# A change to a kernel

A Trainium2 kernel in raw Bass. Each change is traced through the code before it is run; then its result is given, and at the end why.

## The inputs

From the reference program:

~~~python
kernel_name = 'mk_lm_tower_d2_tok_ids768_r4_d96c30'
~~~

The reference program's inputs, by name, type and shape:

~~~text
x: int32 [16, 256]
L0_tok_embedding: float32 [8000, 192]
L0_tok_pos_enc: float32 [256, 192]
L0_tok_ln_g: float32 [4, 192]
L0_tok_ln_b: float32 [4, 192]
L0_tok_Win: float32 [4, 384, 192]
L0_tok_b_in: float32 [4, 384]
L0_tok_convw: float32 [4, 192, 4]
L0_tok_convb: float32 [4, 192]
L0_tok_Wd: float32 [4, 192, 192]
L0_tok_bd: float32 [4, 192]
L0_tok_WB: float32 [4, 192, 192]
L0_tok_bB: float32 [4, 192]
L0_tok_WC: float32 [4, 192, 192]
L0_tok_bC: float32 [4, 192]
L0_tok_Wout: float32 [4, 192, 192]
L0_tok_bout: float32 [4, 192]
L0_attn_Wq: float32 [192, 768]
L0_attn_Wk: float32 [192, 768]
L0_attn_Wv: float32 [192, 384]
L0_attn_Wg: float32 [192, 384]
L0_attn_Wo: float32 [384, 192]
L0_attn_gn_weight: float32 [384]
L0_attn_gn_bias: float32 [384]
L0_ffn_slots: float32 [64, 192]
L0_ffn_scale: float32 [64]
L0_ffn_fc1_weight: float32 [64, 192, 768]
L0_ffn_fc1_bias: float32 [64, 768]
L0_ffn_fc2_weight: float32 [64, 768, 192]
L0_ffn_fc2_bias: float32 [64, 192]
L0_ffn_norm_weight: float32 [192]
L1_attn_qkv_w: float32 [576, 192]
L1_attn_qkv_b: float32 [576]
L1_attn_qkv_B: float32 [576, 192]
L1_attn_proj_w: float32 [192, 192]
L1_attn_proj_b: float32 [192]
L1_attn_proj_B: float32 [192, 192]
L1_ffn_fc1_w: float32 [768, 192]
L1_ffn_fc1_b: float32 [768]
L1_ffn_fc2_w: float32 [192, 768]
L1_ffn_fc2_b: float32 [192]
L1_ffn_gate_pair: float32 [6, 2, 192]
L1_ffn_atom_in_w: float32 [5, 768, 192]
L1_ffn_atom_in_b: float32 [5, 768]
L1_ffn_atom_out_w: float32 [5, 192, 768]
L1_ffn_atom_out_b: float32 [5, 192]
L1_ffn_balance_bias: float32 [6, 2]
~~~

## The kernel

This version passes the check below. Parts that the changes do not touch are left out, as marked.

~~~python
from contextlib import ExitStack
import concourse.bass as bass
import numpy as np
from concourse import mybir
F32 = mybir.dt.float32
I32 = mybir.dt.int32
ALU = mybir.AluOpType
ACT = mybir.ActivationFunctionType
AX_X = mybir.AxisListType.X
P = 128
B, S, D = 16, 256, 192
V = 8000
L = 4
TAPS = 4
HD = D // 2
TILES = B * S // P
GT = 4
NG = TILES // GT
GB = 2
N = GT * P
EPS = 1e-5
NVEC = 26
V_G, V_BT, V_BU, V_BV, V_CW, V_CB, V_BD, V_BB, V_BC = 0, 2, 4, 6, 8, 16, 18, 20, 22
# ... lines 24 to 28 left out
SLOTS, FF = 64, 768
FC = FF // P
RING = 4
H1, HD1 = 12, 16
# ... lines 33 to 35 left out
QT = HD
TH = QT // HD1
QC = H1 // TH
NCLS, NATOMS = 6, 5
CT_N = NCLS * B
def build(nc, A, out, slot_out):
    ctx = ExitStack()
    with ctx:
# ... lines 44 to 47 left out
        banks = ctx.enter_context(nc.psum_tensor("banks", [P, 8, 512], F32))
        X = sb("X", [P, TILES, D])
# ... lines 50 to 53 left out
        ident = sb("ident", [P, P])
# ... lines 55 to 62 left out
        hT = sb("hT", [HD, 2, N])
# ... lines 64 to 130 left out
        b2 = cw(SLOTS, D)
        slT = sb("slT", [HD, 2, SLOTS])
# ... lines 133 to 136 left out
        ca = carve(arena, 0)
        CT = ca(SLOTS, B * S)
        YT = ca(HD, 2, SLOTS, B)
        xw = [ca(P, GT, D) for _ in range(2)]
        tokn = ca(P, GT, D)
# ... lines 142 to 150 left out
        cmx = ca(P, GT)
        Cl = ca(P, GT, SLOTS)
        csum = ca(P, GT)
        crec = ca(P, GT)
        eT = ca(P, GT, SLOTS)
        yv = ca(SLOTS, GB, D)
        ca = carve(arena, B * S + 2 * SLOTS * B)
        y2all = ca(SLOTS, B, D)
        ys = [ca(HD, 2, B) for _ in range(2)]
        hraw = [ca(B, FF) for _ in range(2)]
# ... lines 161 to 168 stand in the diff
        wp1 = aw(HD, 2, D)
        qkb = aw(QT, 2 * QC)
        vb1 = aw(P, D)
        pb1 = aw(P, D)
        assert 2 * 2 * QC * QT + 4 * D + 2 * QC + 2 * D <= 3200
        da = carve(arena, 0)
        qkT = [[da(QT, N) for _ in range(2 * QC)] for _ in range(2)]
        va = [da(P, GT, H1 // 2, 3, HD1) for _ in range(2)]
        pT = [da(P, HG, 2, S) for _ in range(2)]
        probs = [da(P, HG, 2, S) for _ in range(2)]
# ... lines 179 to 231 left out
        s_tr = sem("transposed_in_psum")
        s_hT = sem("hT_evacuated")
# ... lines 234 to 249 left out
        s_qkp = sem("qk_in_psum")
# ... lines 251 to 275 left out
        s_tokn = sem("unit_tokens_ready")
        s_lt = sem("logits_in_psum")
        s_mx = sem("dispatch_max_ready")
        s_nmx = sem("dispatch_max_negated")
        s_E = sem("dispatch_exp_ready")
        s_cmx = sem("combine_max_ready")
        s_sub = sem("combine_shifted")
# ... lines 283 to 306 left out
        s_cp = sem("combine_operands_copied")
        s_y2 = sem("slot_outputs_ready")
        s_co = sem("mixture_out_in_psum")
# ... lines 310 to 313 left out
        s_jp = sem("shared_bank_filled")
        s_je = sem("shared_bank_emptied")
# ... lines 316 to 348 left out
        def wait(eng, s_, v):
            if not isinstance(v, int) or v > 0:
                eng.wait_ge(s_, v)
        def ln_stats(dve, q, t0, mul=1.0, add=EPS):
# ... lines 353 to 359 left out
            dve.tensor_scalar(vare[:, :], mv[:, :, 1], mul, add, ALU.mult, ALU.add).then_inc(s_var, 1)
# ... lines 361 to 363 left out
        def ln_apply(dve, q, t0, free=None):
            dve.wait_ge(s_rstd, q + 1)
            dve.wait_ge(*(free or (s_tr, q * 2)))
# ... lines 367 to 369 left out
        def transpose_group(pe, q, tq=None):
            pe.wait_ge(s_xn, (q + 1) * GT)
            pe.wait_ge(s_hT, (q if tq is None else tq) * 2)
            for k in range(2):
                for i in range(GT):
                    ins = pe.transpose(banks[0:HD, k, i * P:(i + 1) * P], xn[:, i, k * HD:(k + 1) * HD], ident[:, :])
                ins.then_inc(s_tr, 1)
# ... lines 377 to 381 left out
        NT = L * NG
# ... lines 383 to 401 left out
        Q_MIX = NT + NG
        AW = 6 * 16
        Q_ATT = Q_MIX + NG
        JOBS_FIRST = 2 + 2 * QC + GT + 2
# ... lines 406 to 413 left out
        def group_jobs(first, more, more2):
            jobs = {}
            for u in range(UN):
                if more and u % 2 == 0:
                    jobs[u, 0] = ("qk", u // 2)
                if more and u in (1, 5):
                    jobs[u, 0] = ("v", u // 4 * 2)
                    jobs[u, 1] = ("v", u // 4 * 2 + 1)
                if u == 3 and not first:
                    jobs[u, 1] = ("proj", 1)
                if u == 6:
                    jobs[u, 1] = ("proj", 0)
                if more2 and u == UN - 1:
# ... lines 427 to 432 stand in the diff
            body(0, 0, JOBS_FIRST, group_jobs(True, True, True))
            with eng.Fori(0, (NG - 4) // 2) as k:
                body(2 * k + 1, 1, base(2 * k + 1), group_jobs(False, True, True))
                body(2 * k + 2, 0, base(2 * k + 2), group_jobs(False, True, True))
            body(NG - 3, 1, base(NG - 3), group_jobs(False, True, True))
            body(NG - 2, 0, base(NG - 2), group_jobs(False, True, False))
            body(NG - 1, 1, base(NG - 1) - 2, group_jobs(False, False, False))
        JOBS_TAIL = JOBS_FIRST + JOBS * (NG - 1) - 1 - 2 + 2
        def run_mix(body):
            def run(eng):
                body(0, 0, True, False)
                with eng.Fori(0, (NG - 2) // 2) as k:
                    body(2 * k + 1, 1, True, True)
                    body(2 * k + 2, 0, True, True)
                body(NG - 1, 1, True, True)
                body(NG, 0, False, True)
            return run
        def more(i):
            return not isinstance(i, int) or i < NG - 1
        def run_slots(eng, body):
            for r in range(RING):
                body(r, r, 0)
            with eng.Fori(1, SLOTS // RING) as k:
# ... lines 456 to 465 stand in the diff
            for dst, name in ((slots, "slots"), (slot_scale, "slot_scale")):
                sp.dma_start(dst, A[name]).then_inc(s_sw, 16)
            sp.dma_start(vec[:, :, 0:V_NBD], A["vec"]).then_inc(s_vec, 16)
            sp.dma_start(win, A["win"][0]).then_inc(s_win, 16)
            sp.dma_start(pos[:, :, :], A["pos"]).then_inc(s_pos, 16)
            sp.dma_start(boutb, A["bout"].rearrange("(o l) d -> o l d", o=1).broadcast_to((P, L, D))).then_inc(s_vec, 16)
# ... lines 472 to 479 left out
            sp.dma_start(normw, A["normw"].rearrange("(o d) -> o d", o=1).broadcast_to((P, D))).then_inc(s_cw, 16)
# ... lines 481 to 493 left out
            for dst, name in ((vb1, "vb1"), (pb1, "pb1")):
                sp.dma_start(dst, A[name].rearrange("(o d) -> o d", o=1).broadcast_to((P, D))).then_inc(s_aw, 16)
# ... lines 496 to 499 left out
            sp.dma_start(b2f, A["b2f"].rearrange("(o d) -> o d", o=1).broadcast_to((P, D))).then_inc(s_fw, 16)
# ... lines 501 to 512 left out
            sp.dma_start(y2all, slot_out).then_inc(s_y2a, 16)
# ... lines 514 to 517 left out
            sp.wait_ge(s_je, JOBS_TAIL + 1)
# ... lines 519 to 521 left out
            with sp.Fori(0, NG) as g:
                sp.wait_ge(s_eres, 2 * g + 2)
                for t in range(GT):
                    lo = NCLS if t % 2 == 0 else 0
                    sp.dma_start(rows_out[lo:, bass.ds(g * GT + t, 1), :],
                                 X[lo:, bass.ds(g * GT + t, 1), :]).then_inc(s_out, 16)
# ... lines 528 to 532 left out
        def _(pool):
            pool.memset(ident[:, :], 0.0).then_inc(s_const, 1)
# ... lines 535 to 537 left out
            pool.affine_select(out=own_rows[:, :], in_=own_rows[:, :], compare_op=ALU.is_ge, fill=0.0, base=0,
                               pattern=[[-HD1, TH]], channel_multiplier=1).then_inc(s_const, 1)
            pool.wait_ge(s_const, 4)
            pool.affine_select(out=own_rows[:, :], in_=own_rows[:, :], compare_op=ALU.is_ge, fill=0.0, base=HD1 - 1,
                               pattern=[[HD1, TH]], channel_multiplier=-1).then_inc(s_const, 1)
# ... lines 543 to 555 left out
            def step(j, par, on):
                if 2 in on:
                    pool.wait_ge(s_hc, j - 1)
                    wait(pool, s_yp, j - 2)
                    pool.tensor_tensor(hsum, hc[:, 0, :], hc[:, 1, :], ALU.add).then_inc(s_hsum, 1)
                if isinstance(j, int) and j + 4 < NG:
                    gather(j + 4)
                if -2 in on:
# ... lines 564 to 570 left out
                    pool.tensor_tensor(xg, xg, bb, ALU.add).then_inc(s_bout, 1)
            run_tok(pool, step)
            def ret(g, cur, prev):
                if cur:
                    for h in range(H0):
                        for w in range(2):
                            n = 12 * g + 2 * h + w
                            pool.wait_ge(s_rot, 3 * n + 3)
                            pool.tensor_tensor(qk[w][h % 2], qk[w][h % 2], swp[w], ALU.add).then_inc(s_radd, 1)
# ... lines 580 to 595 left out
            def add_bias(g, q0, bias, done):
                pool.wait_ge(s_xn, GT * (q0 + g + 1))
                xg = X[:, bass.ds(g * GT, GT), :]
                pool.tensor_tensor(xg, xg, bias.rearrange("p (o d) -> p o d", o=1).broadcast_to((P, GT, D)),
                                   ALU.add).then_inc(done, 1)
            def separate_keys(U, u, par, keys_out):
                b, c = u // QG, u % QG
                first = c * HG % TH
                pool.wait_ge(s_je, keys_out)
                wait(pool, s_p1, HG * (U - 1))
                k = qkT[par][QC + c * HG // TH][:, b * S:(b + 1) * S]
                pool.tensor_tensor(kd[u % 2], k.rearrange("p (o s) -> p o s", o=1).broadcast_to((QT, HG, S)),
                                   own_rows[:, first:first + HG].rearrange("p (h o) -> p h o", o=1)
                                   .broadcast_to((QT, HG, S)), ALU.mult).then_inc(s_kd, 1)
# ... lines 610 to 643 left out
        def _(dve):
# ... lines 645 to 647 left out
            dve.tensor_tensor(tok_fix[:, :], tok_neg[:, :], tok_i[:, :], ALU.add).then_inc(s_fix, 1)
# ... lines 649 to 663 left out
            def scan_part(j):
# ... lines 665 to 671 left out
                dve.tensor_tensor_scan(hs.rearrange("p k n -> p (k n)"), dec.rearrange("p k n -> p (k n)"),
                                       inp.rearrange("p k n -> p (k n)"), 0.0, ALU.mult, ALU.add).then_inc(s_scan, 1)
# ... lines 674 to 677 left out
            def conv_part(j, par):
# ... lines 679 to 685 left out
                for k in range(2):
                    dve.tensor_scalar(ucv[k], u[:, k, :, 3:3 + S], col(V_CW + 2 * 3 + k), col(V_CB + k),
                                      ALU.mult, ALU.add).then_inc(s_conv, 1)
                for n, tap in enumerate((2, 1, 0)):
                    for k in range(2):
                        dve.wait_ge(s_conv, 8 * j + 2 * n + k + 1)
                        dve.scalar_tensor_tensor(ucv[k], u[:, k, :, tap:tap + S], col(V_CW + 2 * tap + k), ucv[k],
                                                 ALU.mult, ALU.add).then_inc(s_conv, 1)
            def residual_part(j):
# ... lines 695 to 699 left out
                for i in range(GT):
                    xt = X[:, bass.ds(j % NG * GT + i, 1), :].rearrange("p a d -> p (a d)")
                    dve.scalar_tensor_tensor(xt, banks[:, 2 + i // 2, (i % 2) * D:(i % 2 + 1) * D],
                                             ysum[:, i:i + 1], xt,
                                             ALU.mult, ALU.add).then_inc(s_res, 1)
            def step(j, par, on):
# ... lines 706 to 711 left out
                if -2 in on:
                    q = j + 2
                    if isinstance(q, int) and q < NG:
                        dve.wait_ge(s_gath[q], 16 * GT)
                        for b in range(GB):
                            xb = X[:, q * GT + 2 * b:q * GT + 2 * b + 2, :]
                            dve.tensor_tensor(xb, xb, pos[:, :, :], ALU.add).then_inc(s_emb, 1)
                        dve.wait_ge(s_emb, (q + 1) * GB)
# ... lines 720 to 724 left out
            def rotary(g, h, w):
# ... lines 726 to 729 left out
                dve.wait_ge(s_qkp, n + 1)
# ... lines 731 to 750 left out
            def gn_stats(g):
# ... lines 752 to 763 left out
                dve.tensor_tensor(gmv[:, :, 1], gmv[:, :, 1], gmsq, ALU.add).then_inc(s_gn, 1)
            def gn_var(g):
# ... lines 766 to 771 left out
                dve.scalar_tensor_tensor(gvar, gs[:, :, 1], EPS, gmsq, ALU.add, ALU.subtract).then_inc(s_gn, 1)
            def gn_apply(g):
# ... lines 774 to 786 left out
                for c in range(NCH):
                    for b in range(GB):
                        n = 2 * c + b
                        dve.tensor_scalar(ng[:, c, b * S:(b + 1) * S], oT[:, c, b * S:(b + 1) * S], gsc[:, n:n + 1],
                                          gbi[:, n:n + 1], ALU.mult, ALU.add).then_inc(s_gn, 1)
# ... lines 792 to 794 left out
            def ret_residual(g):
                dve.wait_ge(s_rop, g + 1)
                for i in range(2):
                    xt = X[:, bass.ds(g * GT + 2 * i, 2), :]
                    dve.tensor_tensor(xt, banks[:, i, 0:2 * D].rearrange("p (t d) -> p t d", t=2), xt,
                                      ALU.add).then_inc(s_rres, 1)
# ... lines 801 to 825 left out
            def shift_logits(g):
                dve.wait_ge(s_lt, 2 * g + 1)
                dve.reduce_max(mx, banks[0:SLOTS, 2, :].rearrange("p (b t) -> p b t", b=GB), AX_X).then_inc(s_mx, 1)
                dve.wait_ge(s_mx, g + 1)
                wait(dve, s_E, 2 * g)
                dve.tensor_scalar(nmx, mx, -1.0, None, ALU.mult).then_inc(s_nmx, 1)
                dve.wait_ge(s_lt, 2 * g + 2)
# ... lines 833 to 836 left out
                dve.tensor_tensor(Cl, lg, per_tile(cmx, SLOTS), ALU.subtract).then_inc(s_sub, 1)
# ... lines 838 to 841 left out
            def weighted_norm(i, par):
# ... lines 843 to 845 left out
                for t in range(GT):
                    xt = X[:, bass.ds(i * GT + t, 1), :].rearrange("p a d -> p (a d)")
# ... lines 848 to 862 left out
            def unit_tokens(i, par):
                dve.wait_ge(s_rn, i + 1)
                dve.wait_ge(s_tr, 2 * (Q_MIX + i))
                for t in range(GT):
                    dve.tensor_scalar(tokn[:, t, :], xw[par][:, t, :], rn[:, t:t + 1], None, ALU.mult).then_inc(s_tokn, 1)
# ... lines 868 to 895 left out
            def bias_fc1(n, r):
                dve.wait_ge(s_ht, n + 1)
                wait(dve, s_gl, n - 1)
                dve.tensor_tensor(hb[r % 2].rearrange("p (c b) -> p c b", c=FC),
                                  banks[:, 4 + r % 2, 0:FC * B].rearrange("p (c b) -> p c b", c=FC),
                                  b1[:, bass.ds(n, 1), :].rearrange("p o c -> p c o").broadcast_to((P, FC, B)),
                                  ALU.add).then_inc(s_hb, 1)
            def slot(n, r, k):
                if not isinstance(n, int) or n >= 1:
                    bias_fc1(n - 1, (r - 1) % RING)
                dve.wait_ge(s_fc1, n + 1)
                wait(dve, s_ht, n - 1)
                dve.tensor_copy(hraw[r % 2], banks[0:B, 2 * (r % 2):2 * (r % 2) + 2, :].rearrange("p a n -> p (a n)")
# ... lines 909 to 933 stand in the diff
            def norm_apply(g, *free):
                ln_apply(dve, Q_ATT + g, g * GT, free)
            def att_residual(g, b, n):
                job_wait(n)
                dve.wait_ge(s_pb, g + 1)
                xt = X[:, bass.ds(g * GT + 2 * b, 2), :]
                dve.tensor_tensor(xt, banks[:, 6, 0:2 * D].rearrange("p (t d) -> p t d", t=2), xt,
                                  ALU.add).then_inc(s_je, 1)
# ... lines 942 to 945 left out
            def att(g, par, base, jobs):
                for u in range(UN):
# ... lines 948 to 967 left out
                    if u == 2 and (UN - 1, 1) in jobs:
                        norm_stats(g + 2)
                    if u == 4 and (UN - 1, 1) in jobs:
                        norm_apply(g + 2, s_jp, base)
            dve.wait_ge(s_cres, 2 * NG)
            for v in va:
                dve.memset(v[:, :, :, 1, :], 0.0).then_inc(s_da, 1)
            norm_stats(0)
# ... lines 976 to 986 stand in the diff
            def ffn_norm(g):
                ln_stats(dve, Q_FFN + g, g * GT)
                if isinstance(g, int) and g == 0:
                    ln_apply(dve, Q_FFN, 0, (s_jp, JOBS_TAIL))
                else:
                    ln_apply(dve, Q_FFN + g, g * GT, (s_tr, 2 * (Q_ATT + g)))
# ... lines 993 to 1027 left out
            def class_out():
                for a in range(NATOMS):
# ... lines 1030 to 1032 left out
                    for k in range(2):
                        dve.tensor_scalar(classes(cand[1 - role][:, k, :], which),
                                          banks[0:HD, 6 + a % 2, k * w:(k + 1) * w].rearrange("p (n b) -> p n b", b=B),
                                          atom_b2[:, a, k:k + 1], None, ALU.add).then_inc(s_cand, 1)
                for r in range(2):
                    dve.wait_ge(s_candT, 1)
                    wait(dve, s_fin, r)
                    dve.scalar_tensor_tensor(fin[r], banks[0:CT_N, 7, r * D:(r + 1) * D], pick[:, r:r + 1],
                                             fin[0] if r else cls_x, ALU.mult, ALU.add).then_inc(s_fin, 1)
            def ffn(g, par, cur, prev):
                if cur and not (isinstance(g, int) and g == NG - 1):
                    ffn_norm(g + 1)
                if prev:
                    dve.wait_ge(s_f2, g)
                    dve.wait_ge(s_b2f, g)
                    for i in range(2):
                        xt = X[:, bass.ds((g - 1) * GT + 2 * i, 2), :]
                        dve.tensor_tensor(xt, banks[:, 6 + i, 0:2 * D].rearrange("p (t d) -> p t d", t=2), xt,
                                          ALU.add).then_inc(s_eres, 1)
# ... lines 1052 to 1056 left out
            dve.wait_ge(s_je, JOBS_TAIL + 1)
# ... lines 1058 to 1061 left out
        def _(act):
# ... lines 1063 to 1065 left out
            act.activation(slT[:, :, :], banks[0:HD, 0, 0:2 * SLOTS].rearrange("p (k s) -> p k s", k=2),
                           ACT.Identity).then_inc(s_slT, 1)
# ... lines 1068 to 1071 left out
            def step(j, par, on):
                if 0 in on:
                    if not isinstance(j, int) or j >= 2:
                        act.wait_ge(s_conv, 8 * (j - 1))
                    for k in range(2):
                        act.wait_ge(s_uvp, 4 * j + k + 1)
                        act.activation(upad[par][:, k, :, TAPS - 1:],
                                       banks[0:HD, 4 + k, :].rearrange("p (b t) -> p b t", b=GB),
                                       ACT.Identity, bias=col(j // NG, V_BU + k), scale=1.0).then_inc(s_uve, 1)
                    if not isinstance(j, int) or j >= 2:
                        act.wait_ge(s_wop, j - 1)
                    for k in range(2):
                        act.wait_ge(s_uvp, 4 * j + k + 3)
                        act.activation(sv[par][:, k, :], banks[0:HD, 6 + k, :], ACT.Sigmoid,
                                       bias=col(j // NG, V_BV + k), scale=1.0).then_inc(s_uve, 1)
                if -1 in on:
                    q = j + 1
                    act.wait_ge(s_uvp, 4 * q)
                    for k in range(2):
                        act.wait_ge(s_tr, 2 * q + k + 1)
                        act.activation(hT[:, k, :], banks[0:HD, k, :], ACT.Identity,
                                       bias=col(q // NG, V_BT + k), scale=col(q // NG, V_G + k)).then_inc(s_hT, 1)
                if 1 in on:
                    q = j - 1
                    for n, (dst, c, free) in enumerate(((dec, V_NBD, s_scan), (Bs, V_BB, s_inp), (Cs, V_BC, s_hc))):
                        act.wait_ge(free, q)
                        for k in range(2):
                            act.wait_ge(s_zp, 6 * q + 2 * n + k + 1)
                            act.activation(dst[:, k, :], banks[0:HD, 4 + (2 * n + k) % 4, :],
                                           ACT.Sigmoid if n == 0 else ACT.Identity,
                                           bias=col(q // NG, c + k), scale=-1.0 if n == 0 else 1.0).then_inc(s_ze, 1)
            run_tok(act, step)
            def plain_hT(q, free, value):
                act.wait_ge(free, value)
                for k in range(2):
                    act.wait_ge(s_tr, 2 * q + k + 1)
                    act.activation(hT[:, k, :], banks[0:HD, k, :], ACT.Identity).then_inc(s_hT, 1)
            def ret(g, cur, prev):
# ... lines 1110 to 1112 left out
                for i in range(GT):
                    act.wait_ge(s_vgp, 7 * g + i + 1)
                    act.activation(vt[:, i, :], banks[:, 4, 0:HV], ACT.Identity).then_inc(s_vge, 1)
                act.wait_ge(s_ng, g)
                for c in range(NCH):
                    act.wait_ge(s_vgp, 7 * g + GT + c + 1)
                    act.activation(gate[:, c, :], banks[:, 4, :], ACT.Silu).then_inc(s_vge, 1)
                    if c != 1:
                        act.wait_ge(s_pv, H0 * g + (2 if c == 0 else 4))
                        act.activation(oT[:, c // 2, :], banks[:, 5, :], ACT.Identity).then_inc(s_oT, 1)
# ... lines 1123 to 1125 left out
                act.activation(oT[:, 2, :], banks[:, 5, :], ACT.Identity).then_inc(s_oT, 1)
            plain_hT(NT, s_uvp, 4 * NT)
            act.wait_ge(s_res, TOK_DONE)
            run_groups(act, ret)
            def squares(i, par):
                act.wait_ge(s_xw, i + 1)
                wait(act, s_n2c, i)
                wait(act, s_n2, GT * i)
                for t in range(GT):
# ... lines 1135 to 1145 stand in the diff
                    wait(act, s_yv, 2 * g)
                    for b in range(GB):
                        act.activation(E_[:, b * S:(b + 1) * S], banks[0:SLOTS, 2, b * S:(b + 1) * S], ACT.Exp,
# ... lines 1149 to 1167 stand in the diff
            def copy_input(n, r):
                wait(act, s_fc1, n - 1)
                act.activation(ys[r % 2], YT[:, :, bass.ds(n, 1), :].rearrange("p k o b -> p k (o b)"),
                               ACT.Identity).then_inc(s_ys, 1)
            def finish_slot(n, r, k):
# ... lines 1173 to 1178 left out
                act.activation(fo[:, r, :], banks[0:B, 6 + r % 2, 0:D], ACT.Identity).then_inc(s_y2c, 1)
                if r == RING - 1:
                    act.wait_ge(s_y2c, n + 1)
                    act.dma_start(slot_out[bass.ds(RING * k, RING)].rearrange("s b d -> b s d"), fo
                                  ).then_inc(s_y2d, 16)
            def slot(n, r, k):
                copy_input(n, r)
                if not (isinstance(n, int) and n == 0):
                    finish_slot(n - 1, (r - 1) % RING, k if r else k - 1)
# ... lines 1188 to 1206 stand in the diff
                wait(act, s_rd, U - 1)
                for h in range(HG):
                    act.wait_ge(s_neg, HG * U + h + 1)
                    for n in range(2):
                        act.activation(probs[par][:, h, n, :], banks[:, h, n * S:(n + 1) * S], ACT.Exp,
                                       bias=neg_max[:, 2 * h + n:2 * h + n + 1], scale=1.0,
                                       accum_out=den1[par][:, 2 * h + n:2 * h + n + 1]).then_inc(s_ex, 1)
            def keep_output(n_b, used):
                act.wait_ge(s_av, QG * (n_b + 1))
                act.wait_ge(s_jp, used)
                act.activation(aoT, banks[0:HD, 7, :].rearrange("p (k n) -> p k n", k=2), ACT.Identity).then_inc(s_ao, 1)
            def att(g, par, base, jobs):
                for u in range(UN):
                    exps(UN * g + u, u % 2)
                    for k in range(2):
                        if (u, k) in jobs:
                            kind, item, n = jobs[u, k]
                            if kind == "qk":
                                qk_out(1 - par, item, base + n)
                            elif kind == "hT":
                                half_hT(item, base + n)
                    if u == 1 and not (isinstance(g, int) and g == 0):
                        keep_output(GB * g - 1, base)
                    if u == 5:
                        keep_output(GB * g, base + (jobs[3, 1][2] + 1 if (3, 1) in jobs else 0))
            act.wait_ge(s_cres, 2 * NG)
            act.wait_ge(s_qb, 1)
# ... lines 1234 to 1240 stand in the diff
            keep_output(GB * NG - 1, JOBS_TAIL)
            def ffn(g, par, cur, prev):
                if cur:
                    wait(act, s_f2, g - 1)
                    for c in range(FC):
                        act.wait_ge(s_f1, FC * g + c + 1)
                        act.activation(hid[par][:, c, :], banks[:, 2 + (FC * par + c) % 4, :], ACT.Gelu,
                                       bias=b1f[:, c:c + 1], scale=1.0).then_inc(s_gf, 1)
                    if not (isinstance(g, int) and g == NG - 1):
                        plain_hT(Q_ATT + g + 1, s_f1, FC * (g + 1))
                if isinstance(g, int) and g == 0:
# ... lines 1252 to 1257 left out
                    act.activation(cls_T, banks[0:HD, 6, 0:2 * CT_N].rearrange("p (k n) -> p k n", k=2),
                                   ACT.Identity).then_inc(s_clTe, 1)
                    for a in range(NATOMS):
# ... lines 1261 to 1263 left out
                        for c in range(FC):
                            act.activation(classes(cls_h[role][:, c, :], which),
                                           banks[:, 7 - a % 2, c * w:(c + 1) * w].rearrange("p (n b) -> p n b", b=B),
                                           ACT.Gelu, bias=atom_b1[:, a, c:c + 1], scale=1.0).then_inc(s_ag, 1)
                    act.wait_ge(s_cls, CLS_NORMS + 5)
                    act.activation(prob, lg1, ACT.Exp).then_inc(s_cexp2, 1)
            act.wait_ge(s_je, JOBS_TAIL + 1)
# ... lines 1271 to 1274 left out
        def _(pe):
# ... lines 1276 to 1282 left out
            def two_halves(o, w, x):
                pe.matmul(o, w(0), x(0), start=True, stop=False)
                return pe.matmul(o, w(1), x(1), start=False, stop=True)
# ... lines 1286 to 1293 left out
            def y_part(j, transposed):
                pe.wait_ge(s_hsum, j + 1)
                if transposed:
                    pe.wait_ge(s_hT, 2 * (j + 4))
# ... lines 1298 to 1300 left out
            def uv_part(j):
                pe.wait_ge(s_win, (j // NG + 1) * 16)
                pe.wait_ge(s_hT, 2 * j + 2)
                for c in range(4):
                    if not isinstance(j, int) or j >= 2:
                        pe.wait_ge(s_ze, 6 * (j - 2) + (5, 6, 3, 4)[c])
                    two_halves(banks[0:HD, 4 + c, :], lambda k: win[:, k, c * HD:(c + 1) * HD],
                               lambda k: hT[:, k, :]).then_inc(s_uvp, 1)
# ... lines 1309 to 1338 left out
            def vg(g, n):
# ... lines 1340 to 1343 left out
                else:
                    c = n - GT
                    two_halves(banks[:, 4, :], lambda k: wg[:, k, c * P:(c + 1) * P],
                               lambda k: hT[:, k, :]).then_inc(s_vgp, 1)
            def qk_item(g, h, w):
# ... lines 1349 to 1351 left out
                two_halves(banks[:, 2 + w, :], lambda k: (wq, wk)[w][:, k, h * P:(h + 1) * P],
                           lambda k: hT[:, k, :]).then_inc(s_qkp, 1)
# ... lines 1354 to 1377 left out
            def gn_sums(g):
                pe.wait_ge(s_gn, GN_STEPS * g + 14)
                pe.wait_ge(s_hT, 2 * (NT + g + 1) if not isinstance(g, int) or g < NG - 1 else 2 * (NT + NG))
# ... lines 1381 to 1389 left out
            def ret(g, cur, prev):
                if cur:
                    pe.wait_ge(s_hT, 2 * (NT + g) + 2)
# ... lines 1393 to 1408 left out
                if cur:
                    pv(g, H0 - 2)
                    scores(g, H0 - 1)
                    if not (isinstance(g, int) and g == NG - 1):
                        pe.wait_ge(s_rres, 2 * g)
                        transpose_group(pe, NT + g + 1)
                    pv(g, H0 - 1)
            pe.wait_ge(s_rw, RET_W)
            pe.wait_ge(s_ysum, NT)
            transpose_group(pe, NT)
# ... lines 1419 to 1432 stand in the diff
                    for t in range(GT):
# ... lines 1434 to 1449 stand in the diff
                        ins = flip(pe, banks[0:SLOTS, 5, t * P:(t + 1) * P], Cl[:, t, :], ident[:, :], t == 0)
                    ins.then_inc(s_trc, 1)
                    pe.wait_ge(s_eT, g + 1)
                    wait(pe, s_yv, 2 * g)
                    for b in range(GB):
# ... lines 1455 to 1460 stand in the diff
                        for k in range(2):
                            c = (2 * b + k) * SLOTS
                            ins = flip(pe, banks[0:HD, 7, c:c + SLOTS], yv[:, b, k * HD:(k + 1) * HD],
                                       ident[0:SLOTS, 0:SLOTS], b + k == 0)
                    ins.then_inc(s_trY, 1)
# ... lines 1466 to 1490 left out
            def slot(n, r, k):
                if isinstance(n, int) and n == 0:
# ... lines 1493 to 1495 left out
                transpose_hidden(n - 1, before)
                fc1(n, r, k)
                fc2(n - 1, before, k if r else k - 1)
            pe.wait_ge(s_YT, GB * NG)
# ... lines 1500 to 1530 stand in the diff
                pe.wait_ge(s_ao, n_b + 1)
                for t in range(2):
                    ins = two_halves(banks[:, 6, t * D:(t + 1) * D], lambda k: aoT[:, k, t * P:(t + 1) * P],
                                     lambda k: wp1[:, k, :])
                ins.then_inc(s_jp, 1)
            def scores(U, u, par):
                b, c = u // QG, u % QG
                q, k = qkT[par][c * HG // TH], kd[u % 2]
# ... lines 1539 to 1555 left out
            def values_out(U, u, par):
                b, c = u // QG, u % QG
                pe.wait_ge(s_pe, U + 1)
                if c == 0:
                    wait(pe, s_ao, U // QG if isinstance(U, int) else (U - u) // QG + b)
# ... lines 1561 to 1581 left out
            def att(g, par, base, jobs):
                for u in range(UN):
# ... lines 1584 to 1589 left out
                    if u >= 2 or not isinstance(g, int) or g:
                        values_out(U - 2, (u - 2) % UN, par if u >= 2 else 1 - par)
                    if (u, 1) in jobs:
                        run_job(g, base, jobs[u, 1])
            pe.wait_ge(s_aw, AW)
            pe.wait_ge(s_cres, 2 * NG)
# ... lines 1596 to 1604 stand in the diff
            last = UN * NG
            transpose_probs(last - 1, 1)
            values_out(last - 2, UN - 2, 1)
            values_out(last - 1, UN - 1, 1)
            project(GB * NG - 1, JOBS_TAIL)
            def ffn(g, par, cur, prev):
                if cur:
                    pe.wait_ge(s_hT, 2 * (Q_ATT + g) + 2)
                    for c in range(FC):
                        wait(pe, s_gf, FC * g + c - 3)
                        two_halves(banks[:, 2 + (FC * par + c) % 4, :], lambda k: w1f[:, k, c * P:(c + 1) * P],
                                   lambda k: hT[:, k, :]).then_inc(s_f1, 1)
# ... lines 1617 to 1671 left out
            pe.wait_ge(s_je, JOBS_TAIL + 1)
# ... lines 1673 to 1703 left out
def kernel(**a):
# ... lines 1705 to 1732 left out
    data.update(wqk=halves(np.concatenate([wq, wk])), wv1=halves(wv), wp1=halves(m["proj_w"]),
                qkb=np.concatenate([bq, bk]).reshape(2 * QC, QT).T, vb1=bv, pb1=m["proj_b"])
# ... lines 1735 to 1750 left out
~~~

## The check

Each version is built for the chip and then run in the instruction-level simulator with its race detector on. The run must end, and the outputs must be finite and agree with the reference within bounds. A version can fail by a data race, a semaphore race, a deadlock, NaN or inf, wrong values, a read of memory that it has not written, or a refusal by the build. The simulator fills memory that was never written with NaN and refuses most reads of bytes that still belong to an earlier tile. The race detector takes semaphore waits and drains, with what follows from them, as order. Queue order serves between TensorE's matmuls and transposes, except in the row-tile case below; on another engine it does not order a compute instruction's write after an earlier compute instruction's read, whatever the distance. It also counts as data races, when nothing orders them, two engines on one PSUM bank and 32-partition quadrant, reads included; two matmuls from different row tiles of one tiling mode into one bank and quadrant; and two Pool instructions in which different Q7 cores both read or both write the same 16 partitions, the cores being counted from each operand's start partition. A wait on an engine's compute instruction covers its earlier compute instructions. Most reads of SBUF or PSUM bytes last written under another tensor's name are refused, padding included.

## Change 1, to the kernel above

~~~diff
--- before.py
+++ after.py
@@ -161,8 +161,8 @@
         fo = ca(B, RING, D)
         hb = [ca(P, FC * B) for _ in range(2)]
         gl = [ca(P, FC * B) for _ in range(2)]
-        CTs = ca(SLOTS, N)
-        y2 = ca(SLOTS, GB, D)
+        CTs = [ca(SLOTS, N) for _ in range(2)]
+        y2 = [ca(SLOTS, GB, D) for _ in range(2)]
         aw = carve(w_arena, 0)
         wqk = aw(HD, 2, 2 * QC * QT)
         wv1 = aw(HD, 2, D)
@@ -427,6 +427,8 @@
                     jobs[u, 0] = ("hT", 0)
                     jobs[u, 1] = ("hT", 1)
             return {k: (*v, n) for n, (k, v) in enumerate(jobs.items())}
+        def turn(n):
+            return 6 + n % 2
         def run_attention(eng, body):
             def base(g):
                 return JOBS_FIRST + JOBS * g - 1
@@ -456,10 +458,12 @@
                 for r in range(RING):
                     body(RING * k + r, r, k)
         def run_combine(eng, body):
-            body(0, True, False)
-            with eng.Fori(1, NG) as g:
-                body(g, True, True)
-            body(NG, False, True)
+            body(0, 0, True, False)
+            body(1, 1, True, True)
+            with eng.Fori(1, NG // 2) as k:
+                body(2 * k, 0, True, True)
+                body(2 * k + 1, 1, True, True)
+            body(NG, 0, False, True)
         @block.sync
         def _(sp):
             sp.dma_start(tok_i[:, :], A["tok_idx"]).then_inc(s_idx, 16)
@@ -909,25 +913,26 @@
                                 [:, 0:FF]).then_inc(s_hr, 1)
             run_slots(dve, slot)
             bias_fc1(SLOTS - 1, RING - 1)
-            def combine(g, cur, prev):
+            def combine(g, par, cur, prev):
+                if cur:
+                    wait(dve, s_co, g - 1)
+                    dve.tensor_tensor(y2[par], y2all[:, bass.ds(g * GB, GB), :],
+                                      b2.rearrange("p (o d) -> p o d", o=1).broadcast_to((SLOTS, GB, D)),
+                                      ALU.add).then_inc(s_y2, 1)
                 if prev:
                     dve.wait_ge(s_co, g)
                     for i in range(2):
                         xt = X[:, bass.ds((g - 1) * GT + 2 * i, 2), :]
-                        dve.tensor_tensor(xt, banks[:, i, 0:2 * D].rearrange("p (t d) -> p t d", t=2), xt,
+                        dve.tensor_tensor(xt, banks[:, 2 * (1 - par) + i, 0:2 * D].rearrange("p (t d) -> p t d", t=2), xt,
                                           ALU.add).then_inc(s_cres, 1)
-                if cur:
-                    wait(dve, s_co, g)
-                    dve.tensor_tensor(y2, y2all[:, bass.ds(g * GB, GB), :],
-                                      b2.rearrange("p (o d) -> p o d", o=1).broadcast_to((SLOTS, GB, D)),
-                                      ALU.add).then_inc(s_y2, 1)
             dve.wait_ge(s_y2a, 16)
             run_combine(dve, combine)
             def job_wait(n):
                 dve.wait_ge(s_jp, n + 1)
-            def values(par, t, n):
+            def values(par, t, n, bank=6):
                 job_wait(n)
-                dve.tensor_tensor(va[par][:, t, :, ::2, :], banks[:, 6, 0:D].rearrange("p (a h d) -> p a h d", h=2, d=HD1),
+                dve.tensor_tensor(va[par][:, t, :, ::2, :],
+                                  banks[:, bank, 0:D].rearrange("p (a h d) -> p a h d", h=2, d=HD1),
                                   vb1.rearrange("p (a h d) -> p a h d", h=2, d=HD1), ALU.add).then_inc(s_je, 1)
             def norm_stats(g):
                 ln_stats(dve, Q_ATT + g, g * GT)
@@ -976,11 +981,11 @@
             norm_apply(0, s_tr, 2 * Q_ATT)
             dve.wait_ge(s_aw, AW)
             dve.tensor_scalar(qkb[:, 0:QC], qkb[:, 0:QC], HD1 ** -0.5, None, ALU.mult).then_inc(s_qb, 1)
+            norm_stats(1)
+            norm_apply(1, s_jp, 2)
             dve.wait_ge(s_da, 2)
             for t in range(GT):
-                values(0, t, 2 + 2 * QC + t)
-            norm_stats(1)
-            norm_apply(1, s_jp, 2)
+                values(0, t, 2 + 2 * QC + t, turn(2 + 2 * QC + t))
             run_attention(dve, att)
             keep_transposed(UN * NG - 1, 1)
             att_residual(NG - 1, 1, JOBS_TAIL)
@@ -1135,11 +1140,6 @@
                     act.activation(sq[:, t, :], xw[par][:, t, :], ACT.Square, accum_out=n2[:, t:t + 1]).then_inc(s_n2, 1)
             def mix(i, par, cur, prev):
                 g = i - 1
-                if cur:
-                    if isinstance(i, int) and i == 0:
-                        plain_hT(Q_MIX, s_qkp, 12 * NG)
-                    else:
-                        plain_hT(Q_MIX + i, s_lt, 2 * i)
                 if prev:
                     act.wait_ge(s_nmx, g + 1)
                     wait(act, s_tre, g)
@@ -1149,19 +1149,26 @@
                                        bias=nmx[:, b:b + 1], scale=1.0, accum_out=den[:, b:b + 1]).then_inc(s_E, 1)
                     act.wait_ge(s_sub, g + 1)
                     act.activation(Cl, Cl, ACT.Exp).then_inc(s_cexp, 1)
+                if prev:
                     act.wait_ge(s_tre, g + 1)
                     wait(act, s_y, g)
                     act.activation(eT, banks[:, 4, 0:GT * SLOTS].rearrange("p (t s) -> p t s", t=GT),
                                    ACT.Identity).then_inc(s_eT, 1)
                     act.wait_ge(s_trc, g + 1)
                     act.activation(CT[:, bass.ds(g * N, N)], banks[0:SLOTS, 5, :], ACT.Identity).then_inc(s_CT, 1)
+                if cur:
+                    if isinstance(i, int) and i == 0:
+                        plain_hT(Q_MIX, s_qkp, 12 * NG)
+                    else:
+                        plain_hT(Q_MIX + i, s_lt, 2 * i)
+                if more(i):
+                    squares(i + 1, 1 - par)
+                if prev:
                     act.wait_ge(s_trY, g + 1)
                     for b in range(GB):
                         act.activation(YT[:, :, :, bass.ds(g * GB + b, 1)].rearrange("p k s o -> p k (s o)"),
                                        banks[0:HD, 7, b * 2 * SLOTS:(b + 1) * 2 * SLOTS]
                                        .rearrange("p (k s) -> p k s", k=2), ACT.Identity).then_inc(s_YT, 1)
-                if more(i):
-                    squares(i + 1, 1 - par)
             act.wait_ge(s_rres, 2 * NG)
             squares(0, 0)
             run_mix(mix)(act)
@@ -1188,19 +1195,19 @@
             act.wait_ge(s_YT, GB * NG)
             run_slots(act, slot)
             finish_slot(SLOTS - 1, RING - 1, SLOTS // RING - 1)
-            def combine(g, cur, prev):
+            def combine(g, par, cur, prev):
                 if cur:
-                    wait(act, s_co, g)
-                    act.activation(CTs, CT[:, bass.ds(g * N, N)], ACT.Identity).then_inc(s_cp, 1)
+                    wait(act, s_co, g - 1)
+                    act.activation(CTs[par], CT[:, bass.ds(g * N, N)], ACT.Identity).then_inc(s_cp, 1)
             run_combine(act, combine)
             def half_hT(k, n):
                 act.wait_ge(s_jp, n + 1)
                 act.activation(hT[:, k, :], banks[0:HD, 6, :], ACT.Identity).then_inc(s_je, 1)
-            def qk_out(par, i, n):
+            def qk_out(par, i, n, bank=6):
                 w, c = i % 2, i // 2
                 act.wait_ge(s_jp, n + 1)
                 m = w * QC + c
-                act.activation(qkT[par][m], banks[0:QT, 6, :], ACT.Identity, bias=qkb[:, m:m + 1],
+                act.activation(qkT[par][m], banks[0:QT, bank, :], ACT.Identity, bias=qkb[:, m:m + 1],
                                scale=1.0 if w else HD1 ** -0.5).then_inc(s_je, 1)
             def exps(U, par):
                 wait(act, s_pt, U - 1)
@@ -1234,7 +1241,7 @@
             for k in range(2):
                 half_hT(k, k)
             for i in range(2 * QC):
-                qk_out(0, i, 2 + i)
+                qk_out(0, i, 2 + i, turn(2 + i))
             for k in range(2):
                 half_hT(k, JOBS_FIRST - 2 + k)
             run_attention(act, att)
@@ -1419,14 +1426,6 @@
             run_groups(pe, ret)
             def mix(i, par, cur, prev):
                 g = i - 1
-                if cur:
-                    pe.wait_ge(s_tokn, GT * (i + 1))
-                    pe.wait_ge(s_hT, 2 * (Q_MIX + i))
-                    for k in range(2):
-                        for t in range(GT):
-                            ins = pe.transpose(banks[0:HD, k, t * P:(t + 1) * P], tokn[:, t, k * HD:(k + 1) * HD],
-                                               ident[:, :])
-                        ins.then_inc(s_tr, 1)
                 if prev:
                     pe.wait_ge(s_E, 2 * g + 2)
                     wait(pe, s_eT, g)
@@ -1434,16 +1433,6 @@
                         ins = flip(pe, banks[:, 4, t * SLOTS:(t + 1) * SLOTS], E_[:, t * P:(t + 1) * P],
                                    ident[0:SLOTS, 0:SLOTS], t == 0)
                     ins.then_inc(s_tre, 1)
-                if cur:
-                    pe.wait_ge(s_hT, 2 * (Q_MIX + i) + 2)
-                    wait(pe, s_E, 2 * i)
-                    two_halves(banks[0:SLOTS, 2, :], lambda k: slT[:, k, :], lambda k: hT[:, k, :]).then_inc(s_lt, 1)
-                    wait(pe, s_sub, i)
-                    for t in range(GT):
-                        ins = two_halves(banks[:, 3, t * SLOTS:(t + 1) * SLOTS],
-                                         lambda k: hT[:, k, t * P:(t + 1) * P], lambda k: slT[:, k, :])
-                    ins.then_inc(s_lt, 1)
-                if prev:
                     pe.wait_ge(s_cn, g + 1)
                     wait(pe, s_CT, g)
                     for t in range(GT):
@@ -1455,6 +1444,23 @@
                         ins = two_halves(banks[0:SLOTS, 6, b * D:(b + 1) * D], lambda k: eT[:, 2 * b + k, :],
                                          lambda k: xw[1 - par][:, 2 * b + k, :])
                     ins.then_inc(s_y, 1)
+                if cur:
+                    pe.wait_ge(s_tokn, GT * (i + 1))
+                    pe.wait_ge(s_hT, 2 * (Q_MIX + i))
+                    for k in range(2):
+                        for t in range(GT):
+                            ins = pe.transpose(banks[0:HD, k, t * P:(t + 1) * P], tokn[:, t, k * HD:(k + 1) * HD],
+                                               ident[:, :])
+                        ins.then_inc(s_tr, 1)
+                    pe.wait_ge(s_hT, 2 * (Q_MIX + i) + 2)
+                    wait(pe, s_E, 2 * i)
+                    two_halves(banks[0:SLOTS, 2, :], lambda k: slT[:, k, :], lambda k: hT[:, k, :]).then_inc(s_lt, 1)
+                    wait(pe, s_sub, i)
+                    for t in range(GT):
+                        ins = two_halves(banks[:, 3, t * SLOTS:(t + 1) * SLOTS],
+                                         lambda k: hT[:, k, t * P:(t + 1) * P], lambda k: slT[:, k, :])
+                    ins.then_inc(s_lt, 1)
+                if prev:
                     pe.wait_ge(s_yv, 2 * g + 2)
                     wait(pe, s_YT, 2 * g)
                     for b in range(GB):
@@ -1500,31 +1506,32 @@
             run_slots(pe, slot)
             transpose_hidden(SLOTS - 1, RING - 1)
             fc2(SLOTS - 1, RING - 1, SLOTS // RING - 1)
-            def combine(g, cur, prev):
-                if prev:
-                    pe.wait_ge(s_y2, g)
-                    pe.wait_ge(s_cp, g)
+            def combine(g, par, cur, prev):
+                if cur:
+                    pe.wait_ge(s_y2, g + 1)
+                    pe.wait_ge(s_cp, g + 1)
                     wait(pe, s_cres, 2 * (g - 1))
                     for t in range(GT):
-                        ins = pe.matmul(banks[:, t // 2, (t % 2) * D:(t % 2 + 1) * D], CTs[:, t * P:(t + 1) * P],
-                                        y2[:, t // 2, :], start=True, stop=True)
+                        ins = pe.matmul(banks[:, 2 * par + t // 2, (t % 2) * D:(t % 2 + 1) * D],
+                                        CTs[par][:, t * P:(t + 1) * P], y2[par][:, t // 2, :], start=True, stop=True)
                     ins.then_inc(s_co, 1)
             run_combine(pe, combine)
             def task(n):
-                wait(pe, s_je, n)
+                lax = isinstance(n, int) and 2 < n < JOBS_FIRST - 2 and n != 2 + 2 * QC + 1
+                wait(pe, s_je, n - lax)
             def half_transpose(q, k, n):
                 task(n)
                 pe.wait_ge(s_xn, GT * (q + 1))
                 for t in range(GT):
                     ins = pe.transpose(banks[0:HD, 6, t * P:(t + 1) * P], xn[:, t, k * HD:(k + 1) * HD], ident[:, :])
                 ins.then_inc(s_jp, 1)
-            def qk_in(i, n):
+            def qk_in(i, n, bank=6):
                 task(n)
                 m = ((i % 2) * QC + i // 2) * QT
-                two_halves(banks[0:QT, 6, :], lambda k: wqk[:, k, m:m + QT], lambda k: hT[:, k, :]).then_inc(s_jp, 1)
-            def v_in(t, n):
+                two_halves(banks[0:QT, bank, :], lambda k: wqk[:, k, m:m + QT], lambda k: hT[:, k, :]).then_inc(s_jp, 1)
+            def v_in(t, n, bank=6):
                 task(n)
-                two_halves(banks[:, 6, 0:D], lambda k: hT[:, k, t * P:(t + 1) * P],
+                two_halves(banks[:, bank, 0:D], lambda k: hT[:, k, t * P:(t + 1) * P],
                            lambda k: wv1[:, k, :]).then_inc(s_jp, 1)
             def project(n_b, n):
                 task(n)
@@ -1596,9 +1603,9 @@
             for k in range(2):
                 half_transpose(Q_ATT, k, k)
             for i in range(2 * QC):
-                qk_in(i, 2 + i)
+                qk_in(i, 2 + i, turn(2 + i))
             for t in range(GT):
-                v_in(t, 2 + 2 * QC + t)
+                v_in(t, 2 + 2 * QC + t, turn(2 + 2 * QC + t))
             for k in range(2):
                 half_transpose(Q_ATT + 1, k, JOBS_FIRST - 2 + k)
             run_attention(pe, att)
~~~

### Trace

1. Hunks in order.
- `CTs`, `y2` become pairs in `arena`.
- `turn(n)` gives bank 6 or 7.
- `run_combine` is unrolled by two with `par`.
- DVE `combine`: the `y2[par]` write moves first and waits `s_co >= g-1`; the residual reads banks `2*(1-par)+i`; `values` takes a bank.
- DVE prologue: `norm_stats(1)`, `norm_apply(1, s_jp, 2)` move before `values`.
- ACT `mix`: `plain_hT` and `squares` move between the `CT` copy and the `YT` copy.
- ACT `combine` waits `s_co >= g-1`; `qk_out` takes a bank.
- PE `mix`: the token transposes and logits move after the `s_y` matmuls.
- PE `combine` works on group g in banks `2*par+t//2`; `task` waits `s_je >= n-lax`; `qk_in`, `v_in` alternate banks.

2. Constants: TILES=32, NG=8, N=512, QT=96, TH=6, QC=2, JOBS_FIRST=12. Prologue jobs: 0,1 hT, 2..5 qk (ACT empties), 6..9 v (DVE empties), 10,11 hT (ACT).

3. Space. The second carve starts at word 6144 and holds `y2all` 3072, `ys` 64, `hraw` 1536, `fo` 768, `hb`+`gl` 384, ending at 11968. `CTs`, `y2` ended at 12864 and now end at 13760, 3584 bytes more. The first carve reaches 6144+1536+768=8448 plus lines 142 to 150 plus about 1300. The size of `arena` is left out, so the total cannot be formed.

4. Combine. `Fori(1, 4)` gives g=2..7, with 0, 1 and 8 static, so each group runs once. PE at g waits `s_y2`, `s_cp >= g+1`. Is `y2[par]` overwritten while group g-2 reads it? `s_co >= g-1` means groups 0..g-2 are done, which closes it, likewise for `CTs[par]`. At g=3, PE writes banks 2,3 after `s_cres >= 4`, the residuals of groups 0 and 1, and group 1 used banks 2,3. DVE at g=8, par=0 reads banks 2,3, where group 7 (par 1) wrote, after `s_co >= 8`. The first write to banks 2,3 follows the slot phase: DVE's `hraw` copies precede the `s_y2` increment that PE waits on. Totals stay `s_co`=8, `s_cres`=16.

5. Mix, PE order in trip i: E transposes(g), `Cl` transposes(g), y(g), token transposes(i), logits(i), `yv` transposes(g). ACT order: exp E(g), exp `Cl`(g), `eT`, `CT`, `plain_hT`(i), `squares`(i+1), `YT`(g). Cycle? ACT's `s_tre`, `s_trc` waits are met before PE needs `s_hT >= 2*(Q_MIX+i)+2`. ACT reaches `plain_hT` without `s_trY`, and PE's `s_YT >= 2g` belongs to the previous ACT trip. `squares(i+1)` needs `s_xw >= i+2` from DVE before `YT`(g). The DVE `mix` body is left out, so its order cannot be checked. All buffer waits moved with their blocks: `s_E >= 2i` for bank 2, `s_sub >= i` for bank 3, `s_lt >= 2i` for `hT`.

6. Banks by job. `lax` holds for n=3..9 except 7. Job 2: bank 6, `s_je >= 2`. Job 3: bank 7, `>= 2`. Job 4: bank 6, `>= 3`. Job 5: bank 7, `>= 4`. Job 6: bank 6, `>= 5`. Job 7: bank 7, `>= 7`. Job 8: bank 6, `>= 7`. Job 9: bank 7, `>= 8`. Job 10: bank 6, `>= 10`. Each job needs job n-2 emptied, if counts follow job order.

7. Who increments `s_je`, and in what order? ACT gives values 1..5 for jobs 0..4: no DVE increment can come before job 6 is filled, and that needs `s_je >= 5`. Then `qk_out` of job 5 on ACT waits only `s_jp >= 6`, and `values` of job 6 on DVE waits `s_jp >= 7`. PE fills job 6 after `s_je >= 5`, which does not include job 5's evacuation. So the ACT increment of job 5 and the DVE increment of job 6 are unordered, and value 6 can come from either.

8. Does a wait see that? Job 7 is excluded from `lax` and waits `>= 7`, as does job 8. With only those two increments available, 7 needs both, since DVE's job 7 depends on PE passing this wait. No prologue `task` waits for 6. Job 9 waits `>= 8`: the candidates are jobs 7 and 8, both on DVE in queue order, so 8 is job 7, which frees bank 7. Job 10 waits `>= 10`, all of jobs 0..9. ACT's job 10 increment follows from it. Other printed waits on `s_je` are at `JOBS_TAIL + 1` and `keys_out`. The call site of `separate_keys` (lines 610 to 643) is left out; a value of 6 there would be exactly "qk jobs emptied".

9. Following `keys_out`: `separate_keys(U, u, par, keys_out)` waits `s_je >= keys_out` and reads `qkT[par][QC + c*HG//TH]`. For group 0 the keys are written by jobs with w=1: i=1 (job 3, m=2) and i=3 (job 5, m=3). The diff does not touch Pool code. In the passing version `s_je >= 6` meant jobs 0..5 were done. If group 0 uses 6, the wait can now be met by DVE's job 6 while ACT still writes `qkT[0][3]`, and two increments can meet it. If it uses a value of 7 or more, it is sound. The printed lines do not decide this.

10. Bank 7 first use: job 3 writes it after `s_je >= 2`. Its most recent readers before that are the `YT` copy and `fo` copies on ACT, both before `half_hT` on that engine, and a wait on ACT's later instruction covers them. ACT reading bank 6 for job 2 while PE writes bank 7 is a different bank. ACT reads bank 7 (job 5) while DVE reads bank 6 (job 6), also different. DVE's reads of bank 7 begin after `s_jp >= 8`, which follows `s_je >= 7`. The later `values_out` writes to bank 7 come after job 10's `s_je >= 10`.

11. Moved norm. `norm_apply(1, s_jp, 2)` overwrites `xn` after `s_jp >= 2`, both transposes of group 0. It depends on `s_rstd`, whose producer is left out, and on nothing after job 1. `values` then follows. `hT` is rewritten by job 10's `half_hT` after `s_jp >= 11`, which covers the matmuls of jobs 2..9. `va[0]` is still written after `s_da >= 2`, and `s_xn` counts keep their order.

12. Weighing. No printed line yields a certain fault. The riskiest new access is job 7's write to bank 7 across the ACT-to-DVE handover, closed by `n != 2 + 2 * QC + 1`, which keeps its wait at 7. Open risks rest on unseen lines: `keys_out` equal to 6 (semaphore race), the `arena` size (refusal), and DVE's `mix` order (deadlock). On the printed lines the version is expected to pass.

Verdict before the run: it passes the check (chance of passing: 57 in 100).

### Result

The version failed with a semaphore race.

~~~text
SemaphoreRace: Pool (I-738) waits for semaphore $212 shared_bank_emptied >= 6, which can be met by Activation (I-6017) (incremented it to 2), Activation (I-6019) (incremented it to 3), Activation (I-6021) (incremented it to 4), Activation (I-6023) (incremented it to 5), Activation (I-6025) (incremented it to 6) and also by Activation (I-6017) (incremented it to 2), Activation (I-6019) (incremented it to 3), Activation (I-6021) (incremented it to 4), Activation (I-6023) (incremented it to 5), DVE (I-3356) (incremented it to 7): on hardware the wait may pass after either.
~~~

## Trying a fix

Step 9 found it: Pool (I-738) waits `shared_bank_emptied >= 6`, likely `separate_keys`, and DVE (I-3356), job 6, can stand in for Activation (I-6025), job 5. `task(6)` must wait for 6, not 5; then `task(7)` needs no exemption, since 6 already covers job 5.

~~~diff
--- before.py
+++ after.py
@@ -1518,5 +1518,5 @@
             run_combine(pe, combine)
             def task(n):
-                lax = isinstance(n, int) and 2 < n < JOBS_FIRST - 2 and n != 2 + 2 * QC + 1
+                lax = isinstance(n, int) and 2 < n < JOBS_FIRST - 2 and n != 2 + 2 * QC
                 wait(pe, s_je, n - lax)
             def half_transpose(q, k, n):
~~~

PE fills job 6 only after all six Activation increments, so DVE's first increment follows every one that Pool counts. Job 7 waits for 6, with bank 7 emptied by job 5; jobs 8 and 9 wait for 7 and 8, DVE increments in queue order; job 10 still waits for 10. No count or space changes, and Activation can reach 6 without DVE or Pool. The remaining risk is a second fault hidden in the left-out `mix` or attention lines. Chance of passing: 85 in 100.

The patched version passed the check.

The pass confirms that the Pool wait is no longer ambiguous; the patched version was not run on a chip. The patch cures the fault, giving up job 6's fill during job 5's emptying and letting job 7's fill overlap job 6's emptying. "Activation can reach 6 without DVE or Pool" is false: it waits for `s_qb`, from DVE. Naming `separate_keys` guesses at left-out lines. No run tested the change's hunks alone.

## Why change 1 failed

The rule comes from the check and the message: a wait must not be satisfiable by different sets of increments. Before the change, `wait(pe, s_je, n)` held job 6 until 6, so DVE's `values` followed every one of ACT's qk increments.

Harm on a chip is not settled. The wait can pass while `qkT[0][3]` is still being written, but unit 0 reads `qkT[0][2]`, from job 3, which both sets include. Units from `U = 2` on also wait on `s_p1`, whose producer, like `HG`, is left out.

The trace in hindsight. Steps 6 and 7 hold: "value 6 can come from either" is the fault, and step 9 pointed to the Pool wait. Step 12 went wrong. It called job 7's write to bank 7 "closed by `n != 2 + 2 * QC + 1`", which is true but covers only that write. The same line leaves job 6 lax, so the verdict rested on no engine waiting for 6, although the step listed that as an open risk.

The value of `keys_out` is not printed. The printed `separate_keys` does read `qkT[par][QC + c * HG // TH]`, whose last writer for group 0 is job 5, so 6 was the likeliest value and a semaphore race the better forecast.

Step 9 suggests a stale read of `qkT[0][3]` without weighing `wait(pool, s_p1, HG * (U - 1))`; no run shows that read. The `arena` growth and the `mix` reordering also stand in the patched version, so neither was a fault under the check. Step 3's "about 1300" is a miscount: the printed `cmx`, `Cl`, `csum`, `crec`, `eT` and `yv` add to 908 words, which has no bearing on the failure.

To carry over. When a producer's wait on a counter shared by two emptying engines is loosened by one, list each value that either engine can now give and check it against every waiter, including engines the diff does not touch. At the handover, wherever some engine waits for the count that the first engine's last increment completes, the second engine's first increment must stay ordered after that last increment or after the wait itself.
